# A change to a kernel

A Trainium2 kernel in raw Bass. Each change is traced through the code before it is run; then its result is given, and at the end why.

## The inputs

From the reference program:

~~~python
kernel_name = 'mk_flamingo_gated_d4_seqx_r8_3b4ec9'
~~~

The reference program's inputs, by name, type and shape:

~~~text
x: float32 [4, 512, 128]
ctx_1024: float32 [4, 77, 128]
mask_Bx1xSxS2_ff0: float32 [4, 1, 512, 77]
mask_1x1xSxS2_ik1: int32 [1, 1, 512, 77]
mask_Bx1x1xS2_fk0: float32 [4, 1, 1, 77]
g_xattn: float32 [4]
g_ffn: float32 [4]
L0_xattn_Wq: float32 [128, 128]
L0_xattn_bq: float32 [128]
L0_xattn_Wk: float32 [128, 128]
L0_xattn_bk: float32 [128]
L0_xattn_Wv: float32 [128, 128]
L0_xattn_bv: float32 [128]
L0_xattn_Wo: float32 [128, 128]
L0_xattn_bo: float32 [128]
L0_ffn_w_gate: float32 [352, 128]
L0_ffn_w_up: float32 [352, 128]
L0_ffn_w_down: float32 [128, 352]
L1_xattn_wo_w: float32 [128, 128]
L1_xattn_wo_b: float32 [128]
L1_ffn_router_w: float32 [8, 128]
L1_ffn_router_b: float32 [8]
L1_ffn_w1: float32 [8, 128, 512]
L1_ffn_b1: float32 [8, 512]
L1_ffn_w2: float32 [8, 512, 128]
L1_ffn_b2: float32 [8, 128]
L1_ffn_gamma: float32 [128]
L1_ffn_beta: float32 [128]
L2_xattn_Wq: float32 [8, 8]
L2_xattn_Wk: float32 [8, 8]
L2_xattn_Wv: float32 [8, 8]
L2_xattn_Wo: float32 [128, 128]
L2_xattn_bo: float32 [128]
L2_ffn_weight: float32 [128, 128]
L2_ffn_bias: float32 [128]
L3_xattn_WQ: float32 [128, 128]
L3_xattn_WK: float32 [128, 128]
L3_xattn_WV: float32 [128, 128]
L3_xattn_WO: float32 [128, 128]
L3_ffn_router_w: float32 [16, 128]
L3_ffn_bias: float32 [16]
L3_ffn_gate_w: float32 [16, 128, 128]
L3_ffn_up_w: float32 [16, 128, 128]
L3_ffn_down_w: float32 [16, 128, 128]
L3_ffn_sh_gate_w: float32 [128, 256]
L3_ffn_sh_up_w: float32 [128, 256]
L3_ffn_sh_down_w: float32 [256, 128]
~~~

## The kernel

This version passes the check below. Parts that the changes do not touch are left out, as marked.

~~~python
from contextlib import ExitStack
import numpy as np
import concourse.bass as bass
from concourse import mybir
F32 = mybir.dt.float32
F32R = mybir.dt.float32r
BF16 = mybir.dt.bfloat16
I32 = mybir.dt.int32
ALU = mybir.AluOpType
ACT = mybir.ActivationFunctionType
AX_X = mybir.AxisListType.X
B, S, D = 4, 512, 128
K = 77
H, DH = 16, 8
P = 128
TPB = S // P
T = B * TPB
# ... lines 18 to 26 left out
NG, EPG, TKG, TOPK = 4, 4, 2, 4
NX = NE + 2
CH = [(0, 110), (110, 88), (198, 110)]
RUNS = [(0, 0, 77, 0, 0), (1, 0, 33, 0, 77), (1, 33, 77, 1, 0), (2, 0, 44, 1, 44), (2, 44, 77, 2, 0), (3, 0, 77, 2, 33)]
NCH = 3 * G
VC = 18
NV = 4 * G
PAIRS = [(0, 0), (0, 1), (1, 1), (1, 2)]
ORDER = [(2 * f + i, j) for f in range(2) for i, j in ((0, 0), (0, 1), (1, 0), (1, 1), (0, 2), (1, 2))]
QUADS = [((0, 0, 0), (0, 1, 1), (1, 0, 0), (1, 1, 1)), ((0, 0, 1), (0, 1, 2), (1, 0, 1), (1, 1, 2))]
PTR = 8
def pos_of(g, j): return ORDER.index((g, j))
# ... lines 39 to 45 stand in the diff
    return [(k + 1, u) for u in range(first + 3 * c, min(first + 3 * c + 3, 4 * TPB))] if 0 <= k + 1 < B else []
def quads_with(q): return 4 * (q // NCH) + 2 * (q % NCH // 6) + (1 if q % NCH % 6 in (0, 2) else 2)
KS = 98
SHARED = [NE, NE + 1]
STEPS = [(b, e) for b in (0, 1) for e in SHARED] + [(b, e) for b in (0, 1) for e in range(NE)] \
    + [(b, e) for b in (2, 3) for e in SHARED + list(range(NE))]
NS = len(STEPS)
ROUTE_PARTS = 11
CRING = 4
WEIGHTS_AT = {0: 0, 15: 1, 31: 2, 50: 3}
RESULT_AT = {24: 0, 40: 1, 58: 2}
RESIDUAL_AT = {26: 0, 42: 1, 60: 2}
# ... lines 58 to 72 left out
def program(nc, a, out):
    with ExitStack() as ctx:
# ... lines 75 to 78 left out
        ps = ctx.enter_context(nc.psum_tensor("ps", [P, 8, 512], F32))
# ... lines 80 to 83 left out
        identb = sb("identb", [P, P], BF16)
# ... lines 85 to 110 left out
        mv = sb("mv", [P, T, 2])
        var = sb("var", [P, T])
        nhv = sb("nhv", [P, T])
        nt = sb("nt", [P, T])
        rs = sb("rs", [P, T])
        rd = sb("rd", [P, T])
        nsh = sb("nsh", [P, T])
# ... lines 118 to 205 left out
        dve_chain, act_chain, pool_chain = sem("dve_chain"), sem("act_chain"), sem("pool_chain")
# ... lines 207 to 211 left out
        km_ready, m1_taken, m3_scaled, m3_rows, moe_split, moe_lo = [sem(n) for n in (
            "km_ready", "m1_taken", "m3_scaled", "m3_rows", "moe_split", "moe_lo")]
        stats_ready, xn_ready, rstd_ready, xT_ps, xT_ready = [sem(n) for n in (
            "stats_ready", "xn_ready", "rstd_ready", "xT_ps", "xT_ready")]
# ... lines 216 to 230 left out
            "xlo_done", "rt_ps", "rt_sig", "c_done", "cT_ps", "cT_ready")]
        g3_ps, u3_ps, s3_done, sc_done, a1_done, h_hi, h_lo, x_final, stored = [sem(n) for n in (
            "g3_ps", "u3_ps", "s3_done", "sc_done", "a1_done", "h_hi", "h_lo", "x_final", "stored")]
        hi3_ready = sem("hi3_ready")
        y3_ready, yT3_ps, dw_hi, dw_lo = sem("y3_ready"), sem("yT3_ps"), sem("dw_hi"), sem("dw_lo")
        c_out = [sem(f"c_out{b}") for b in range(B)]
        cb_in = [sem(f"cb_in{r}") for r in range(CRING)]
        hq_scaled, nsh_ready, own_shift = sem("hq_scaled"), sem("nsh_ready"), sem("own_shift")
        inner_ready = sem("inner_ready")
        z_scales, z_scaled, z_steps = sem("z_scales"), sem("z_scaled"), sem("z_steps")
        am_w_part, am_w_ps, am_w_all = sem("am_w_part"), sem("am_w_ps"), sem("am_w_all")
        f3_step, ld_down, ld_ffn1, o_zero = sem("f3_step"), sem("ld_down"), sem("ld_ffn1"), sem("o_zero")
# ... lines 243 to 249 stand in the diff
        def shift_of(m): return own_shift if m in OWN else nsh_ready
        LN_OF = {t: 4 * (t + 1) for t in range(8)}
        block = ctx.enter_context(nc.Block())
        def wq_of(l): return [wp[:, 0, :], ident[:, :], l2w[:, 0, :], wp[:, 6, :]][l]
        def wk_of(l): return [wp[:, 1, :], ident[:, :], l2w[:, 1, :], wp[:, 7, :]][l]
        def wv_of(l): return [wp[:, 2, :], ident[:, :], l2w[:, 2, :], wp[:, 8, :]][l]
        def wo_of(l): return [wp[:, 3, :], wp[:, 4, :], wp[:, 5, :], wp[:, 9, :]][l]
        def linker(eng, chain):
            n = [0]
            def link(ins):
                n[0] += 1
                ins.then_inc(chain, 1)
                eng.wait_ge(chain, n[0])
            return link
        T_LN = [0, 2, 3, 4, 6, 7]
        def nT(t, b): return 4 * T_LN.index(t) + b
# ... lines 266 to 272 left out
        def values_out(eng, l):
# ... lines 274 to 277 left out
            for h, k0, k1, j, r0 in RUNS:
                m, c = PAIRS.index((h // 2, j)), h % 2 * DH
# ... lines 280 to 296 left out
        def _(sp):
# ... lines 298 to 377 left out
            for l in range(L):
                for k in range(-2, B):
# ... lines 380 to 397 left out
                    if k == 0 and l + 1 < L:
                        sp.dma_start(v_parts[l + 1], a["vn"].unsqueeze(1).to_broadcast([P, B, NV * VC])).then_inc(v_fill[l + 1], 16)
# ... lines 400 to 424 left out
        def _(pool):
# ... lines 426 to 432 left out
            def key_rows(n):
# ... lines 434 to 437 left out
                for dst, src in ((kmH, kcH), (kmL, kcL)):
                    last = pool.tensor_tensor(
                        dst[:, n % 2, :].rearrange("p (h k) -> p h k", k=K),
                        src[:, l, b * K:(b + 1) * K].bitcast(F32).unsqueeze(1).to_broadcast([P, HG, K]),
                        groupsel[:, :].unsqueeze(2).to_broadcast([P, HG, K]), ALU.mult)
# ... lines 443 to 456 left out
                    link(pool.tensor_copy(hi[:, (i - 1) % 2, :], m1s[:, :]))
                    pool.tensor_tensor(lo[:, (i - 1) % 2, :], m1s[:, :], hi[:, (i - 1) % 2, :].bitcast(F32), ALU.subtract).then_inc(m1_taken, 1)
                else:
                    pool.tensor_scalar(m2T[:, :], m1s[:, :].bitcast(I32), 0.0, -1e20, ALU.is_equal, ALU.mult).then_inc(m1_taken, 1)
            def last_masks():
                pool.wait_ge(ld_const, 48)
                link(pool.tensor_scalar(m3f[:, :, :], m3f[:, :, :], -1e9 / SCALE[3], None, ALU.mult))
                link(pool.tensor_copy(m3h[:, :, :], m3f[:, :, :]))
                link(pool.tensor_scalar(m3h[:, :, :], m3h[:, :, :].bitcast(F32), pick[:, 0:1], None, ALU.mult))
                pool.tensor_tensor(m3f[:, :, :], m3f[:, :, :], m3h[:, :, :].bitcast(F32), ALU.subtract).then_inc(m3_scaled, 1)
                pool.wait_ge(m3_scaled, 1)
            def mask_rows(n):
                pool.wait_ge(st_ps, NCH * (n - 2))
                pool.wait_ge(rstd_ready, ln_count[0])
                pool.wait_ge(m_split, n - 1)
                pool.tensor_copy(KG[96:98, n % 3, :, :].rearrange("p g (h k) -> p (g h) k", k=K),
                                 m3f[96:98, n % B, :].unsqueeze(1).to_broadcast([2, H, K])).then_inc(m3_rows, 1)
                pool.wait_ge(m3_rows, n - 3 * B + 1)
            def split_experts(hi, lo, n):
                pool.wait_ge(ld_moe, 16 * (2 + n))
                pool.tensor_copy(hi[:, :, :], mst[:, :, :]).then_inc(moe_split, 1)
                pool.wait_ge(moe_split, n + 1)
                pool.tensor_tensor(lo[:, :, :], mst[:, :, :], hi[:, :, :].bitcast(F32),
                                   ALU.subtract).then_inc(moe_lo, 1)
            def split_down(j):
                if j == 0:
                    pool.wait_ge(ld_down, 16)
                    pool.wait_ge(km_ready, N)
                s = slice(6 * j, 6 * j + 6)
                pool.tensor_copy(dwH[:, s, :], dwS[:, s, :]).then_inc(dw_hi, 1)
                pool.wait_ge(dw_hi, j + 1)
                pool.tensor_tensor(dwL[:, s, :], dwS[:, s, :], dwH[:, s, :].bitcast(F32), ALU.subtract).then_inc(dw_lo, 1)
            ln_count = [0]
            def refine(m, nb=1):
                b = m[1]
                s = slice(b * TPB, (b + nb) * TPB)
                v, t, y = nhv[:, s], nt[:, s], rs[:, s]
                ln_count[0] += nb
                pool.wait_ge(stats_ready, LN_ORDER.index(m) + nb)
                for step in range(3):
                    link(pool.tensor_tensor(t, v, y, ALU.mult))
                    link(pool.tensor_tensor(t, t, y, ALU.mult))
                    link(pool.tensor_scalar(t, t, 1.5, None, ALU.add))
                    ins = pool.tensor_tensor(y, y, t, ALU.mult)
                    if step < 2:
                        link(ins)
                ins.then_inc(rstd_ready, nb)
            def shift(m):
                b = m[1]
                s = slice(b * TPB, (b + 1) * TPB)
                pool.wait_ge(rstd_ready, BY_POOL.index(m) + 1)
                link(pool.tensor_tensor(nsh[:, s], mv[:, s, 0], rs[:, s], ALU.mult))
                pool.tensor_scalar(nsh[:, s], nsh[:, s], -1.0, None, ALU.mult).then_inc(nsh_ready, 1)
            def work_of(j):
                v, nb = job_of(j)
                w = [qw[:, i, 0:nb * 16].rearrange("p (b e) -> p b e", e=16) for i in range(2)]
                s = [qs2[:, j % 2, i, 0:nb].unsqueeze(2).to_broadcast([P, nb, 16]) for i in range(2)]
                return v, w, s
            def quantise_begun(j):
                v, w, s = work_of(j)
                pool.wait_ge(z_scales, j + 1)
                if j >= 1:
                    wait_job(pool, j - 1)
                pool.tensor_tensor(w[0], v, s[1], ALU.mult).then_inc(z_scaled, 1)
# ... lines 521 to 526 left out
            def multiply(j):
# ... lines 528 to 530 left out
                pool.tensor_tensor(h, v, hscale[:, j % 2, :].unsqueeze(2).to_broadcast([P, 44, 16]),
# ... lines 532 to 534 left out
            for w in range(3):
                last = pool.tensor_tensor(
                    l2w[:, w, :].rearrange("p (h e) -> p h e", e=DH),
                    l2rep[:, w:w + 1, :].to_broadcast([P, H, DH]),
                    headsel[:, :].unsqueeze(2).to_broadcast([P, H, DH]), ALU.mult)
            last.then_inc(l2w_ready, 1)
            key_rows(1)
            refine((0, 2), 2)
            pool.wait_ge(ld_ident, 16)
            pool.tensor_copy(identb[:, :], ident[:, :]).then_inc(const_set, 1)
            key_rows(2)
            for l in range(L):
                for k in range(-2, B + 1):
# ... lines 548 to 552 left out
                        mask_rows(n + 2)
                    if 0 <= k < B and n + 3 < N:
                        key_rows(n + 3)
                    if 0 <= k + 1 < B:
                        split_maxima(n + 1)
                    if l == 0 and k == 0:
                        for j in range(2):
                            quantise_begun(j)
                            quantise_ended(j)
                    if l == 0 and k in (2, 3):
                        quantise_begun(k + 1)
                        quantise_ended(k + 1)
# ... lines 565 to 572 stand in the diff
                        mask_parts((3, 4, 0, 5)[k + 1])
                    if l == 1 and k == 1:
                        last_masks()
                    if l == 2 and k == 0:
                        split_experts(gH, gL, 0)
                    if l == 2 and k == 1:
                        split_experts(uH, uL, 1)
                    if k >= 1:
                        refine((2 * l + (l > 1) + 1, k - 1))
                        if l == 0:
                            shift((1, k - 1))
                    if l == 3 and 1 <= k <= 3:
                        split_down(k - 1)
# ... lines 586 to 594 stand in the diff
                    for b in (1, 2):
                        refine((7, b))
                        shift((7, b))
                if l == 3:
                    for n, (b, e) in enumerate(STEPS):
                        if e < NE:
                            k = b * NE + e
                            pool.wait_ge(s3_done, n + 1)
                            pool.wait_ge(cb_in[k % CRING], 16 * (k // CRING + 1))
                            pool.tensor_tensor(sg[:, n % 3, :], sg[:, n % 3, :], cb[:, k % CRING, :], ALU.mult).then_inc(sc_done, 1)
        @block.scalar
        def _(act):
# ... lines 607 to 620 left out
            act.dma_start(v_parts[0], a["vn"].unsqueeze(1).to_broadcast([P, B, NV * VC])).then_inc(v_fill[0], 16)
# ... lines 622 to 625 left out
            def normalise_out(m):
                act.wait_ge(shift_of(m), shift_count(m))
                for i in range(m[1] * TPB, (m[1] + 1) * TPB):
                    ins = act.activation(xn[:, i, :], x[:, i, :], ACT.Identity, bias=nsh[:, i:i + 1], scale=rs[:, i:i + 1])
                ins.then_inc(xn_ready, 1)
# ... lines 631 to 650 left out
            def attention(l):
                def xT_one(b):
                    act.wait_ge(xT_ps, nT(2 * l, b) + 1)
                    act.activation(xnT[:, b, :], ps[:, q_bank(l, b), :], ACT.Copy).then_inc(xT_ready, 1)
                def q_one(b):
                    n = l * B + b
                    act.wait_ge(q_ps, n + 1)
                    if n >= 2:
                        act.wait_ge(q_out[n % 2], 32 * (n // 2))
                    act.activation(hiT[:, n % 2, :], ps[:, q_bank(l, b), :], ACT.Identity, bias=bq[:, l:l + 1]).then_inc(q_hi, 1)
# ... lines 661 to 682 left out
                if l >= 1:
                    (ffn0, ffn1, ffn2)[l - 1](xT_one, q_one)
                if l not in HEADS:
                    xT_one(0)
                    q_one(0)
# ... lines 688 to 690 left out
                    xT_one(1)
                    q_one(1)
                if l == 0:
                    kv_out(3)
                    parts_out(1)
                    values_out(act, 0)
                for k in range(-1, last + 1):
                    for c in range(NCH):
                        if c == 0 and 0 <= k and k + 2 < B:
                            xT_one(k + 2)
                        if c == 2 and 0 <= k and k + 2 < B:
                            q_one(k + 2)
                        if 0 <= k < B:
                            weigh(k, c)
                        if c == 7 and 0 <= k + 1 < B:
# ... lines 706 to 711 stand in the diff
                            ffn_weights_out()
                        if c == (6 if k == B else 3) and k >= 2 and l == 0:
                            normalise_out((1, k - 2))
                        if c == 7 and k == B - 1 and l == 0:
                            xqT_out(0)
                        if k == B and l == 0 and c in (2, 6):
                            silu(c // 3)
                            silu(c // 3 + 1)
                        if c == 5 and 1 <= k <= last:
                            attT_out(l * B + k - 1)
                        if c == 9 and 0 <= k < B:
                            sums_out(l * B + k, 0)
                        if c == 1 and 1 <= k <= last:
                            sums_out(l * B + k - 1, 1)
                        if l == 3 and k in (2, 3):
# ... lines 727 to 729 left out
                            if c == (11, 9)[k - 2]:
                                router_out(slice((k - 2) * TPB, (k - 1) * TPB), 2)
# ... lines 732 to 745 left out
            def ffn0(xT_one, q_one):
# ... lines 747 to 751 left out
                for j in range(2, T // 2 + 2):
                    if j in (3, 5):
                        xqT_out((j + 1) // 2)
                    if j in (5, 7):
                        normalise_out((2, j // 2 - 2))
# ... lines 757 to 759 left out
                    if j == 3:
                        normalise_out((1, B - 1))
                    if j in (5, 7):
                        xT_one(j // 2 - 2)
                    if j >= 2:
                        hT_out(2 * j - 4)
                        if j in (5, 7):
                            q_one(j // 2 - 2)
                        hT_out(2 * j - 3)
                normalise_out((2, 2))
            def ffn1(xT_one, q_one):
                def inner_out(b):
                    m = (4, b)
                    act.wait_ge(shift_of(m), shift_count(m))
                    for i in range(b * TPB, (b + 1) * TPB):
                        ins = act.activation(xn[:, i, :], xn[:, i, :], ACT.Identity, bias=nsh[:, i:i + 1], scale=rs[:, i:i + 1])
                    ins.then_inc(inner_ready, 1)
                xT_out(3, 0)
                for b in range(B):
# ... lines 779 to 784 left out
                        if b == 3 and c == 1:
                            inner_out(1)
                    if b + 1 < B:
                        xT_out(3, b + 1)
                    if b == 1:
                        inner_out(0)
                    if b == 2:
                        normalise_out((5, 0))
                        xT_one(0)
                        q_one(0)
                inner_out(2)
                normalise_out((5, 1))
# ... lines 797 to 814 stand in the diff
                def weights_out(b):
                    act.wait_ge(cT_ps, b + 1)
                    if b >= 2:
                        act.wait_ge(c_out[b - 2], 16)
                    act.activation(cT[:, b % 2, :], ps[0:TPB * NE, 6 if b == 0 else 7, 0:P], ACT.Copy).then_inc(cT_ready, 1)
                def hidden_high(n):
                    act.wait_ge(a1_done, n + 1)
                    if n >= 3:
                        act.wait_ge(f3_step, n - 2)
                    act.activation(hH[:, n % 3, :], ps[:, up_bank(n), :], ACT.Copy).then_inc(h_hi, 1)
                def result_out(b):
                    act.wait_ge(f3_step, STEPS.index((b, NE - 1)) + 1)
# ... lines 827 to 830 left out
                for n in range(NS):
# ... lines 832 to 844 left out
                    if n == ROUTER_AT:
                        router_out(slice(2 * TPB, 4 * TPB), 7)
# ... lines 847 to 854 left out
        def _(dve):
# ... lines 856 to 901 left out
            def bias_values():
                dve.wait_ge(v_evac, 1)
                dve.wait_ge(ld_rows, 16)
                dve.tensor_tensor(vs[:, 0:B, :], vs[:, 0:B, :],
                                  rows[0:K, R_BV:R_BV + 1, :].to_broadcast([K, B, D]), ALU.add).then_inc(v_biased, 1)
# ... lines 907 to 917 left out
            def statistics(src, b):
                tiles = range(b * TPB, (b + 1) * TPB)
                s = slice(b * TPB, (b + 1) * TPB)
# ... lines 921 to 923 left out
                for i in tiles:
                    ins = dve.bn_aggr(mv[:, i, :], st[:, i, :])
                link(ins)
                dve.tensor_scalar(nhv[:, s], mv[:, s, 1], EPS, -0.5, ALU.add, ALU.mult)
                link(dve.tensor_scalar(var[:, s], mv[:, s, 1], EPS, None, ALU.add))
                dve.tensor_scalar(rs[:, s].bitcast(I32), var[:, s].bitcast(I32), -0.5, RSQRT_GUESS,
                                  ALU.mult, ALU.add).then_inc(stats_ready, 1)
            def refine_own(m):
                b = m[1]
                v, t, y = [w[:, b * TPB:(b + 1) * TPB] for w in (nhv, nt, rs)]
                dve.wait_ge(stats_ready, LN_ORDER.index(m) + 1)
# ... lines 935 to 938 left out
                if m in SHIFTED:
                    s = slice(b * TPB, (b + 1) * TPB)
                    link(dve.tensor_tensor(nsh[:, s], mv[:, s, 0], rs[:, s], ALU.mult))
                    dve.tensor_scalar(nsh[:, s], nsh[:, s], -1.0, None, ALU.mult).then_inc(own_shift, 1)
            def apply(src, n, b):
                if (n, b) not in OWN:
                    dve.wait_ge(rstd_ready, BY_POOL.index((n, b)) + 1)
                for i in range(b * TPB, (b + 1) * TPB):
                    ins = dve.tensor_scalar(xn[:, i, :], src[:, i, :], mv[:, i, 0:1], rs[:, i:i + 1], ALU.subtract, ALU.mult)
# ... lines 948 to 953 left out
            def quantise_batch(b):
# ... lines 955 to 961 left out
                link(quant_steps(w, v, s[1].unsqueeze(2).to_broadcast([P, 32, 16])))
                dve.tensor_tensor(v, w[0], s[0].unsqueeze(2).to_broadcast([P, 32, 16]), ALU.mult).then_inc(xq_done, 1)
                dve.wait_ge(xq_done, b + 1)
            def normalise(n, h):
# ... lines 966 to 970 left out
                dve.tensor_tensor(att[:, :, 64 * h:64 * h + 64].rearrange("p t (s h d) -> p t s h d", s=4, h=2),
                                  o[:, :, 0:16].rearrange("p (t s) (h d) -> p t s h d", s=4, h=2),
                                  rden[:, h, :, :].rearrange("p (t s) h -> p t s h", s=4).unsqueeze(4).to_broadcast([P, TPB, 4, 2, DH]),
# ... lines 974 to 982 left out
            def compare(src, m):
                v1 = rk1[:, 0:TPB * m * m].rearrange("p (t e j) -> p t e j", e=m, j=m)
                v2 = rk2[:, 0:TPB * m * m].rearrange("p (t e j) -> p t e j", e=m, j=m)
                mine = src.unsqueeze(3).to_broadcast([P, TPB, m, m])
                other = src.unsqueeze(2).to_broadcast([P, TPB, m, m])
                first = low[:, 0:m, 0:m].unsqueeze(1).to_broadcast([P, TPB, m, m])
                return v1, v2, mine, other, first
            def route(b, part):
                ts = slice(b * TPB, (b + 1) * TPB)
                if part == 0:
                    if b == 0:
                        dve.wait_ge(ld_moe, 48)
                    link(dve.tensor_tensor(sel[:, ts, :], sco[:, ts, :], rbias[:, :].unsqueeze(1).to_broadcast([P, TPB, NE]), ALU.add))
# ... lines 996 to 1010 left out
                if part == 2:
                    gb = grk[:, ts, :].unsqueeze(3).to_broadcast([P, TPB, NG, EPG])
# ... lines 1013 to 1038 left out
                if part == 10:
                    dve.tensor_tensor(c, c, norm.unsqueeze(2).to_broadcast([P, TPB, NE]), ALU.mult).then_inc(c_done, 1)
# ... lines 1041 to 1048 left out
            def statistics_piece(src, b, p):
                tiles = range(b * TPB, (b + 1) * TPB)
                s = slice(b * TPB, (b + 1) * TPB)
                if p < 2:
                    for i in tiles[2 * p:2 * p + 2]:
                        ins = dve.bn_stats(st[:, i, :], src[:, i, :])
                    if p == 1:
                        link(ins)
                if p == 2:
                    for i in tiles:
                        ins = dve.bn_aggr(mv[:, i, :], st[:, i, :])
                    link(ins)
                if p == 3:
                    dve.tensor_scalar(nhv[:, s], mv[:, s, 1], EPS, -0.5, ALU.add, ALU.mult)
# ... lines 1063 to 1080 stand in the diff
                    dve.wait_ge(f0_ps, b + 1)
                    dve.scalar_tensor_tensor(out=xs, in0=ps[:, 6 + b % 2, :].rearrange("p (t d) -> p t d", d=D),
                                             scalar=tg[:, 4:5], in1=xs, op0=ALU.mult, op1=ALU.add).then_inc(f0_done, 1)
# ... lines 1084 to 1091 stand in the diff
                    dve.wait_ge(f1_ps, b + 1)
                    dve.tensor_tensor(yb[:, :, :], ps[:, 4 + b % 2, :].rearrange("p (t d) -> p t d", d=D),
                                      rows[:, R_B2, :].unsqueeze(1).to_broadcast([P, TPB, D]), ALU.add).then_inc(f1_read, 1)
                    dve.wait_ge(f1_read, b + 1)
                if p == 1:
                    link(dve.tensor_tensor(xn[:, s, :], xn[:, s, :], yb[:, :, :], ALU.add))
                if 2 <= p <= 5:
                    statistics_piece(xn, b, p - 2)
            def piece_of_ffn1(b, p):
                s = slice(b * TPB, (b + 1) * TPB)
                if p == 0:
                    dve.wait_ge(inner_ready, b + 1)
                    link(dve.tensor_tensor(xn[:, s, :], xn[:, s, :], rows[:, R_GAM, :].unsqueeze(1).to_broadcast([P, TPB, D]), ALU.mult))
                if p == 1:
                    link(dve.tensor_tensor(xn[:, s, :], xn[:, s, :], rows[:, R_BET, :].unsqueeze(1).to_broadcast([P, TPB, D]), ALU.add))
                if p == 2:
                    link(dve.scalar_tensor_tensor(out=x[:, s, :], in0=xn[:, s, :], scalar=tg[:, 5:6], in1=x[:, s, :], op0=ALU.mult, op1=ALU.add))
                if 3 <= p <= 6:
                    statistics_piece(x, b, p - 3)
            def last_of_ffn2(p):
                b = B - 1
                xs = x[:, b * TPB:(b + 1) * TPB, :]
                if p == 0:
                    dve.wait_ge(f2_ps, B)
                    dve.scalar_tensor_tensor(out=y8[:, :, :], in0=ps[:, 6 + b % 2, :].rearrange("p (t d) -> p t d", d=D), scalar=am[:, 6:7],
                                             in1=rows[:, R_FB2, :].unsqueeze(1).to_broadcast([P, TPB, D]), op0=ALU.mult, op1=ALU.add).then_inc(f2_read, 1)
                    dve.wait_ge(f2_read, B)
                if p == 1:
# ... lines 1120 to 1127 stand in the diff
                if j >= 3:
                    dve.wait_ge(hqT_ps, 2 * j - 4)
                dve.tensor_tensor(h, ps[:, 2:4, 0:FI], fsg[:, :, :], ALU.mult).then_inc(h_done, 1)
                dve.wait_ge(h_done, j + 1)
                if j >= 2:
                    dve.wait_ge(hq_done, j - 1)
                link(dve.tensor_reduce(hscale[:, j % 2, :], h.rearrange("p t (n e) -> p (t n) e", e=16), AX_X, ALU.max,
                                       apply_absolute_value=True))
            def rounded(j):
                v = fh[:, j % 3, :, :].rearrange("p t (n e) -> p (t n) e", e=16)
                w = [qh[:, j % 2, i, :].rearrange("p (b e) -> p b e", e=16) for i in range(2)]
                link(quant_scales(hscale[:, j % 2, :], qs[:, 1, :]))
                quant_steps(w, v, qs[:, 1, :].unsqueeze(2).to_broadcast([P, 44, 16])).then_inc(hq_scaled, 1)
# ... lines 1141 to 1149 left out
            def attention(l):
# ... lines 1151 to 1166 left out
                def residual_read(b):
# ... lines 1168 to 1171 left out
                    bo = rows[:, (R_BO0, R_BO1, R_BO2)[l], :].unsqueeze(1).to_broadcast([P, TPB, D])
# ... lines 1173 to 1182 left out
                def after(k, c):
# ... lines 1184 to 1189 left out
                    if k == 3 and l == 3:
                        if c == 0:
                            scores_out(slice(0, TPB))
# ... lines 1193 to 1285 left out
            def ffn1(q_rest, maximum):
                def inner_sum(b):
                    s = slice(b * TPB, (b + 1) * TPB)
                    y = ps[:, 4 + b % 2, :].rearrange("p (t d) -> p t d", d=D)
                    dve.wait_ge(f1_ps, b + 1)
                    dve.tensor_tensor(yb[:, :, :], y, rows[:, R_B2, :].unsqueeze(1).to_broadcast([P, TPB, D]), ALU.add).then_inc(f1_read, 1)
# ... lines 1292 to 1294 left out
                    if (4, b) in OWN:
                        refine_own((4, b))
                def residual(b):
                    s = slice(b * TPB, (b + 1) * TPB)
                    dve.wait_ge(inner_ready, b + 1)
                    g = rows[:, R_GAM, :].unsqueeze(1).to_broadcast([P, TPB, D])
                    be = rows[:, R_BET, :].unsqueeze(1).to_broadcast([P, TPB, D])
                    link(dve.tensor_tensor(xn[:, s, :], xn[:, s, :], g, ALU.mult))
                    link(dve.tensor_tensor(xn[:, s, :], xn[:, s, :], be, ALU.add))
                    link(dve.scalar_tensor_tensor(out=x[:, s, :], in0=xn[:, s, :], scalar=tg[:, 5:6], in1=x[:, s, :], op0=ALU.mult, op1=ALU.add))
                    next_input(3, b)
                    if (5, b) in OWN:
                        refine_own((5, b))
                inner_sum(0)
                residual(0)
                inner_sum(1)
                inner_sum(2)
                q_rest(0)
                residual(1)
                for u in range(4 * TPB):
# ... lines 1315 to 1321 stand in the diff
            def ffn2(q_rest, maximum):
                dve.tensor_reduce(am[:, 0:1], am[:, 8:8 + B], AX_X, ALU.max).then_inc(am_part, 1)
                dve.wait_ge(am_ps, 1)
                link(dve.tensor_reduce(am[:, 2:3], ps[:, 3, 0:P], AX_X, ALU.max))
                amax_to_scale(am[:, 2:3], am[:, 4:5], am[:, 0:1])
                link(dve.tensor_tensor(am[:, 6:7], am[:, 0:1], am[:, 12:13], ALU.mult))
                def residual(b):
                    xs = x[:, b * TPB:(b + 1) * TPB, :]
                    y = ps[:, 6 + b % 2, :].rearrange("p (t d) -> p t d", d=D)
                    fb = rows[:, R_FB2, :].unsqueeze(1).to_broadcast([P, TPB, D])
                    dve.wait_ge(f2_ps, b + 1)
                    dve.scalar_tensor_tensor(out=y8[:, :, :], in0=y, scalar=am[:, 6:7], in1=fb, op0=ALU.mult, op1=ALU.add).then_inc(f2_read, 1)
# ... lines 1334 to 1336 left out
                    if (7, b) in OWN:
# ... lines 1338 to 1340 left out
                        dve.wait_ge(x8T_ps, b)
                    quant8(xn[:, b * TPB:(b + 1) * TPB, :].rearrange("p t d -> p (t d)"),
                           x8b[:, :, :].rearrange("p t d -> p (t d)"), am[:, 4:5], S).then_inc(x8_done, 1)
                    dve.wait_ge(x8_done, b + 1)
                quantised(0)
                quantised(1)
                residual(0)
                quantised(2)
                residual(1)
                q_rest(0)
                quantised(3)
# ... lines 1352 to 1358 stand in the diff
                    xs = x[:, b * TPB:(b + 1) * TPB, :]
                    dve.wait_ge(yT3_ps, b + 1)
                    dve.scalar_tensor_tensor(out=xs, in0=ps[:, 7, :].rearrange("p (t d) -> p t d", d=D),
                                             scalar=tg[:, 7:8], in1=xs, op0=ALU.mult, op1=ALU.add).then_inc(x_final, 1)
                def hidden_low(n):
                    dve.wait_ge(h_hi, n + 1)
                    if n >= 3:
                        dve.wait_ge(f3_step, n - 2)
                    dve.tensor_tensor(hL[:, n % 3, :], ps[:, up_bank(n), :], hH[:, n % 3, :].bitcast(F32), ALU.subtract).then_inc(h_lo, 1)
                for n, (b, e) in enumerate(STEPS):
                    if e < NE:
# ... lines 1370 to 1378 left out
                    if n == 1:
                        scores_out(slice(TPB, 2 * TPB))
# ... lines 1381 to 1388 left out
                    if n == ROUTER_AT + 1:
                        scores_out(slice(2 * TPB, 4 * TPB))
# ... lines 1391 to 1410 left out
        def _(pe):
# ... lines 1412 to 1448 left out
                             cmb[:, b * TPB:(b + 1) * TPB, :].rearrange("p t e -> p (t e)"), ident[:, :]).then_inc(cT_ps, 1)
            def turn_sums(n, h):
                pe.wait_ge(o_out, 2 * n + h + 1)
                if n == B - 1 and h == 0:
                    pe.wait_ge(exp_done, NCH * n + NCH - 1)
                if n == 2 * B and h == 0:
                    pe.wait_ge(am_w_all, 1)
                if h == 1:
                    pe.wait_ge(att_done, 2 * n + 1)
                elif n >= 1:
                    pe.wait_ge(y_done, n)
# ... lines 1460 to 1465 stand in the diff
                    ins = pe.transpose(ps[:, tail_bank(n, 1), i * P:(i + 1) * P], att[:, i, :], ident[:, :])
                ins.then_inc(attT_ps, 1)
            def project(n):
                pe.wait_ge(attT_ready, n + 1)
                for i in range(TPB):
                    ins = pe.matmul(ps[:, tail_bank(n, 1), i * D:(i + 1) * D], attT[:, i * P:(i + 1) * P], wo_of(n // B), start=True, stop=True)
                ins.then_inc(y_ps, 1)
            def attention(l):
                def turn_input(b):
                    n = l * B + b
                    pe.wait_ge(xn_ready, 4 * (2 * l) + b + 1)
                    if b == 1:
                        pe.wait_ge(q_lo, n)
                    elif b >= 2:
                        pe.wait_ge(mT_ready, n - 1)
                    for k in range(TPB):
                        ins = pe.transpose(ps[:, q_bank(l, b), k * P:(k + 1) * P], xn[:, b * TPB + k, :], ident[:, :])
                    ins.then_inc(xT_ps, 1)
                def queries(b):
                    pe.wait_ge(xT_ready, nT(2 * l, b) + 1)
                    pe.matmul(ps[:, q_bank(l, b), :], wq_of(l), xnT[:, b, :], start=True, stop=True).then_inc(q_ps, 1)
                def scores(b, i, g):
                    n = l * B + b
                    u = n * 4 * TPB + i * G + g
                    q = slice(i * P, (i + 1) * P)
# ... lines 1491 to 1531 left out
                def turned_scores(b, c):
# ... lines 1533 to 1539 left out
                    o, r = ps[0:w, 4 + q % 2, :], slice(r0, r0 + w)
# ... lines 1541 to 1548 left out
                def weighted_sums(b, f, s):
# ... lines 1550 to 1555 left out
                    for i, t, j in QUADS[s]:
                        g, p0 = 2 * f + i, 32 * (2 * i + t)
                        q = n * NCH + pos_of(g, j)
                        pe.matmul(ps[p0:p0 + VC, 6 + f, :], VN[:, n % 3, g * 4 + PAIRS.index((t, j)), :], PT[:, q % PTR, :],
                                  start=s == 0, stop=s == 1, skip_group_check=True).then_inc(pv_done, 1)
                if l >= 1:
                    (ffn0, ffn1, ffn2)[l - 1](turn_input, queries, scores)
                if l not in HEADS:
                    turn_input(0)
                    queries(0)
# ... lines 1566 to 1568 left out
                    turn_input(1)
                    queries(1)
# ... lines 1571 to 1574 left out
                    pe.wait_ge(ones_set, 1)
                    pe.wait_ge(const_set, 5)
                    pe.wait_ge(o_zero, 2)
                for k in range(-1, B + (l < 3)):
                    if l == 1 and k == 0:
                        pe.wait_ge(f0_done, B)
                    if l == 2 and k == 0:
                        pe.wait_ge(f1_read, B)
                    if l == 3 and k == 0:
                        pe.wait_ge(f2_read, B)
                    for c in range(NCH):
                        if c == 0 and 0 <= k and k + 2 < B:
# ... lines 1587 to 1592 stand in the diff
                            turned_scores(k, c)
                        if c == 0 and k >= 1:
                            weighted_sums(k - 1, 1, 1)
                        if c in (5, 7, 11) and 0 <= k < B:
                            weighted_sums(k, c // 11, c // 7 % 2 * (c < 11))
                        if c == 2 and k >= 1:
                            turn_sums(l * B + k - 1, 1)
                        if c == 4 and k >= 1:
                            att_transposed(l * B + k - 1)
                        if c == 4 and k == 0 and l == 2:
                            pe.wait_ge(am_w_part, 1)
                            pe.transpose(ps[:, 3, 0:P], am[:, 1:2].to_broadcast([P, P]), ident[:, :]).then_inc(am_w_ps, 1)
# ... lines 1605 to 1640 left out
            def up(i):
                b, q = i // TPB, slice(i % TPB * P, (i % TPB + 1) * P)
# ... lines 1643 to 1649 left out
            def ffn0(turn_input, queries, scores):
# ... lines 1651 to 1670 left out
                for j in range(2, T // 2 + 2):
# ... lines 1672 to 1676 left out
                    if j in (5, 7):
                        turn_input(j // 2 - 2)
# ... lines 1679 to 1682 left out
                    if j >= 2:
# ... lines 1684 to 1686 left out
                        if j in (5, 7):
                            queries(j // 2 - 2)
# ... lines 1689 to 1693 left out
            def ffn1(turn_input, queries, scores):
# ... lines 1695 to 1704 left out
                xn_transposed(3, 0)
                for b in range(B):
                    pe.wait_ge(xT_ready, nT(3, b) + 1)
                    for c in range(4):
                        if 4 * b + c >= 2:
                            pe.wait_ge(h1_ready, 4 * b + c - 1)
                        pe.matmul(ps[:, h1_bank(c), :], w1s[:, c * P:(c + 1) * P], xnT[:, b, :], start=True, stop=True).then_inc(h1_ps, 1)
                    if b + 1 < B:
                        xn_transposed(3, b + 1)
                    second(b)
                    if b == 2:
                        turn_input(0)
# ... lines 1717 to 1725 stand in the diff
                pe.transpose(ps[:, 5, 0:64].bitcast(BF16), w8b[:, :], identb[:, :]).then_inc(w8T_ps, 1)
                pe.wait_ge(am_part, 1)
# ... lines 1728 to 1753 stand in the diff
                    hi, lo = in_of(b)
                    if n == 0:
                        pe.wait_ge(moe_lo, 2)
                        pe.wait_ge(max_done, 4 * TPB * N)
                        pe.wait_ge(exp_done, NCH * N - 1)
                    if n == 1:
                        pe.wait_ge(rt_sig, 2)
                    if n == 2:
                        pe.wait_ge(att_done, 2 * N - 1)
                    g, u = ps[:, n % 2, :], ps[:, up_bank(n), :]
                    if n >= 2:
                        pe.wait_ge(s3_done, n - 1)
# ... lines 1766 to 1838 left out
def layout(i):
# ... lines 1840 to 1849 left out
    for h, k0, k1, j, r0 in RUNS:
        for g in range(G):
            vn[r0:r0 + k1 - k0, g * 4 + PAIRS.index((h // 2, j)), 2 * DH + h % 2] = 1
# ... lines 1853 to 1899 left out
~~~

## The check

Each version is built for the chip and then run in the instruction-level simulator with its race detector on. The run must end, and the outputs must be finite and agree with the reference within bounds. A version can fail by a data race, a semaphore race, a deadlock, NaN or inf, wrong values, a read of memory that it has not written, or a refusal by the build. The simulator fills memory that was never written with NaN and refuses most reads of bytes that still belong to an earlier tile.

## Change 1, to the kernel above

~~~diff
--- before.py
+++ after.py
@@ -39,7 +39,7 @@
 HEADS = (1, 2, 3)
 def units_of(l, k, c):
     if l in HEADS and k == -1:
-        return [(1, u) for u in range(3 * c - 24, min(3 * c - 21, 10))] if c >= 8 else []
+        return [(1, u) for u in (range(2) if c == 6 else range(3 * c - 22, min(3 * c - 19, 10)) if c >= 8 else ())]
     if k == -1 and c > 5:
         return [(1, u) for u in (range(2) if c == 6 else range(2 * c - 14, 2 * c - 12) if c > 7 else ())]
     first = 10 if k == 0 else 0
@@ -243,7 +243,7 @@
         LN_ORDER = [(n, b) for n in range(4) for b in range(B)] \
             + [(4, 0), (5, 0), (4, 1), (4, 2), (5, 1), (4, 3), (5, 2), (5, 3)] \
             + [(n, b) for n in range(6, 9) for b in range(B)]
-        OWN = [(0, 0), (0, 1), (4, 0), (5, 0)] + [(2, b) for b in range(B)] + [(7, 0), (7, 3)]
+        OWN = [(0, 0), (0, 1), (4, 0), (5, 0)] + [(2, 0), (2, 1), (7, 0)]
         SHIFTED = [(n, b) for n in (1, 2) for b in range(B)] + LN_ORDER[4 * B:6 * B] + [(7, b) for b in range(B)]
         BY_POOL = [m for m in LN_ORDER if m not in OWN]
         def shift_count(m): return [k for k in SHIFTED if (k in OWN) == (m in OWN)].index(m) + 1
@@ -565,8 +565,11 @@
                     if l == 0 and k == B:
                         multiply(0)
                     if l == 2 and k == -1:
-                        refine((5, B - 1))
-                        shift((5, B - 1))
+                        refine((5, 2))
+                        shift((5, 2))
+                    if l >= 1 and k == -1:
+                        refine((2 * l + (l > 1), B - 1))
+                        shift((2 * l + (l > 1), B - 1))
                     if l == 0 and k in (-1, 1, 3):
                         mask_parts((k + 1) // 2)
                     if l == 1 and k in (-1, 0, 2):
@@ -586,9 +589,11 @@
                 if l == 0:
                     for j in range(1, T // 2):
                         multiply(j)
+                    refine((2, 2))
+                    shift((2, 2))
                 if l == 1:
                     for m in LN_ORDER[4 * B:6 * B]:
-                        if m not in OWN and m != (5, B - 1):
+                        if m not in OWN and m not in ((5, 2), (5, B - 1)):
                             refine(m)
                             shift(m)
                 if l == 2:
@@ -706,6 +711,8 @@
                             maxima_out(k + 1)
                             if l == 0 and k == -1:
                                 maxima_in(act, 0, (2, 3))
+                        if c == 8 and k == -1 and l == 2:
+                            normalise_out((5, 2))
                         if c == 8 and k == 0 and l >= 1:
                             normalise_out((2 * l + (l > 1), 3))
                         if c == 3 and k == B - 1 and l == 0:
@@ -797,18 +804,20 @@
                 xT_one(1)
                 q_one(1)
                 inner_out(3)
-                normalise_out((5, 2))
             def ffn2(xT_one, q_one):
                 act.wait_ge(w8T_ps, 1)
                 act.activation(w8T[:, :], ps[:, 5, 0:64].bitcast(BF16), ACT.Copy).then_inc(w8T_ready, 1)
                 for b in range(B):
+                    if b >= 2:
+                        xT_one(b - 2)
+                    if b == 2:
+                        q_one(0)
                     act.wait_ge(x8T_ps, b + 1)
                     if b >= 2:
                         act.wait_ge(f2_ps, b - 1)
                     act.activation(x8T[:, b % 2, :], ps[:, 4, 0:256].bitcast(BF16), ACT.Copy).then_inc(x8T_ready, 1)
-                    if b >= 2:
-                        xT_one(b - 2)
-                        q_one(b - 2)
+                    if b == 3:
+                        q_one(1)
                     if b >= 1:
                         normalise_out((7, b - 1))
             def ffn3():
@@ -1063,18 +1072,6 @@
                     link(dve.tensor_scalar(var[:, s], mv[:, s, 1], EPS, None, ALU.add))
                     dve.tensor_scalar(rs[:, s].bitcast(I32), var[:, s].bitcast(I32), -0.5, RSQRT_GUESS,
                                       ALU.mult, ALU.add).then_inc(stats_ready, 1)
-            def root_piece(m, p):
-                s = slice(m[1] * TPB, (m[1] + 1) * TPB)
-                v, t, y = nhv[:, s], nt[:, s], rs[:, s]
-                if p == 0:
-                    dve.wait_ge(stats_ready, LN_ORDER.index(m) + 1)
-                if p < 3:
-                    link(dve.tensor_tensor(t, v, y, ALU.mult))
-                    link(dve.tensor_tensor(t, t, y, ALU.mult))
-                    link(dve.scalar_tensor_tensor(out=y, in0=t, scalar=1.5, in1=y, op0=ALU.add, op1=ALU.mult))
-                if p == 3:
-                    link(dve.tensor_tensor(nsh[:, s], mv[:, s, 0], rs[:, s], ALU.mult))
-                    dve.tensor_scalar(nsh[:, s], nsh[:, s], -1.0, None, ALU.mult).then_inc(own_shift, 1)
             def piece_of_ffn0(b, p):
                 xs = x[:, b * TPB:(b + 1) * TPB, :]
                 if p == 0:
@@ -1084,8 +1081,6 @@
                     dve.wait_ge(f0_done, b + 1)
                 if 1 <= p <= 4:
                     statistics_piece(x, b, p - 1)
-                if 5 <= p <= 8:
-                    root_piece((2, b), p - 5)
             def piece_of_inner_sum(b, p):
                 s = slice(b * TPB, (b + 1) * TPB)
                 if p == 0:
@@ -1120,8 +1115,6 @@
                     link(dve.scalar_tensor_tensor(out=xs, in0=y8[:, :, :], scalar=tg[:, 6:7], in1=xs, op0=ALU.mult, op1=ALU.add))
                 if 2 <= p <= 5:
                     statistics_piece(x, b, p - 2)
-                if 6 <= p <= 9:
-                    root_piece((7, b), p - 6)
             def product(j):
                 h = fh[:, j % 3, :, :]
                 dve.wait_ge(silu_done, 2 * j + 2)
@@ -1315,7 +1308,7 @@
                     maximum(0, u // G, u % G)
                     if u < 6:
                         piece_of_inner_sum(B - 1, u)
-                    if u == 8:
+                    if u == 10:
                         q_rest(1)
                     if 6 <= u <= 12:
                         piece_of_ffn1(2, u - 6)
@@ -1352,7 +1345,7 @@
                 residual(2)
                 for u in range(4 * TPB):
                     maximum(0, u // G, u % G)
-                    if u == 5:
+                    if u == 4:
                         q_rest(1)
             def ffn3():
                 def residual(b):
@@ -1460,6 +1453,9 @@
                 for i in range(TPB):
                     ins = pe.transpose(ps[:, tail_bank(n, h), i * P:i * P + 114], o_sb[0:114, h, i * P:(i + 1) * P], ident[0:114, 0:114])
                 ins.then_inc(oT_ps, 1)
+            def fill(count):
+                for _ in range(count):
+                    pe.matmul(ps[:, 3, :].rearrange("p (a b) -> p a b", b=P), identb[:, :], identb[:, :].unsqueeze(1).to_broadcast([P, 4, P]), start=True, stop=True)
             def att_transposed(n):
                 pe.wait_ge(att_done, 2 * n + 2)
                 for i in range(TPB):
@@ -1587,6 +1583,8 @@
                             turn_input(k + 2)
                         for b, u in units_of(l, k, c):
                             scores(b, u // G, u % G)
+                            if k == -1 and l != 1:
+                                fill(2 if l == 3 else 1)
                         if c == 2 and 0 <= k and k + 2 < B:
                             queries(k + 2)
                         if 0 <= k < B:
@@ -1717,9 +1715,10 @@
                         queries(0)
                 for u in range(4 * TPB):
                     scores(0, u // G, u % G)
-                    if u == 3:
+                    fill(1)
+                    if u == 6:
                         turn_input(1)
-                    if u == 5:
+                    if u == 8:
                         queries(1)
             def ffn2(turn_input, queries, scores):
                 pe.wait_ge(w8_done, 1)
@@ -1728,26 +1727,27 @@
                 pe.transpose(ps[:, 3, 0:P], am[:, 0:1].to_broadcast([P, P]), ident[:, :]).then_inc(am_ps, 1)
                 pe.wait_ge(w8T_ready, 1)
                 for b in range(B):
+                    if b >= 2:
+                        turn_input(b - 2)
+                    if b == 2:
+                        queries(0)
                     pe.wait_ge(x8_done, b + 1)
                     if b >= 1:
                         pe.wait_ge(x8T_ready, b)
                     for i in range(TPB):
                         ins = pe.transpose(ps[:, 4, i * 64:(i + 1) * 64].bitcast(BF16), x8b[:, i, :], identb[:, :])
                     ins.then_inc(x8T_ps, 1)
+                    if b == 3:
+                        queries(1)
                     pe.wait_ge(x8T_ready, b + 1)
                     if b >= 2:
                         pe.wait_ge(f2_read, b - 1)
                     for i in range(TPB):
                         ins = pe.matmul(ps[:, 6 + b % 2, i * D:(i + 1) * D], x8T[:, b % 2, i * P:(i + 1) * P], w8T[:, :], start=True, stop=True)
                     ins.then_inc(f2_ps, 1)
-                    if b == 2:
-                        turn_input(0)
-                        queries(0)
-                turn_input(1)
                 for u in range(4 * TPB):
                     scores(0, u // G, u % G)
-                    if u == 2:
-                        queries(1)
+                    fill(1)
             def ffn3():
                 def gate_up(n, b, e):
                     pe.wait_ge(xlo_done, b + 1)
~~~

### Trace

1. Hunks in order.
- `units_of`: at k == -1 for l in HEADS, the batch-1 score units are spread differently over c.
- `OWN` loses (2,2), (2,3), (7,3), so `BY_POOL`, `shift_count`, `rstd_ready`, `nsh_ready` and `own_shift` change.
- Pool, k == -1: refine and shift of (5,2) at l == 2, and of (2,3), (5,3), (7,3) at l = 1, 2, 3.
- Pool, tail of l == 0: refine and shift (2,2). Tail of l == 1 skips (5,2).
- Act: `normalise_out((5, 2))` moves from ffn1 to l == 2, k == -1, c == 8.
- Act ffn2: `xT_one` and `q_one` are reordered round the `x8T` copy.
- DVE: `root_piece` and both calls are removed. `q_rest(1)` moves to u == 10 (ffn1) and u == 4 (ffn2).
- PE: new `fill` writes all of PSUM bank 3 from `identb`; it is called after scores at k == -1 (l = 0, 2, 3) and in ffn1 and ffn2.
- PE ffn1: `turn_input(1)` at u == 6, `queries(1)` at u == 8. PE ffn2: both move into the b loop.

2. Are the units still covered? Old: c=8 gives 0-2, c=9 3-5, c=10 6-8, c=11 9. New: c=6 gives 0,1, c=8 `range(2,5)`, c=9 5-7, c=10 8,9, c=11 `range(11,10)`, empty. Units 0 to 9 appear once each, in order, and `first = 10` continues at k == 0.

3. Does the pool's order match `BY_POOL`? New list: (0,2),(0,3),(1,0..3),(2,2),(2,3),(3,0..3),(4,1),(4,2),(5,1),(4,3),(5,2),(5,3),(6,0..3),(7,1),(7,2),(7,3),(8,0..3). Pool code: `refine((0, 2), 2)`; l=0, k=1..4 gives (1,0..3); tail (2,2); l=1, k=-1 gives (2,3), then (3,·); tail (4,1),(4,2),(5,1),(4,3); l=2, k=-1 (5,2),(5,3), then 2·2+1+1 = 6; tail (7,1),(7,2); l=3, k=-1 (7,3), then (8,·). The orders agree, so `shift` waiting `BY_POOL.index(m) + 1` names its own refine.

4. Shift counts. Non-own members of `SHIFTED`: (1,0..3) 1-4, (2,2) 5, (2,3) 6, (4,1) 7, (4,2) 8, (5,1) 9, (4,3) 10, (5,2) 11, (5,3) 12, (7,1..3) 13-15. The pool increments `nsh_ready` in that sequence. Own: (2,0),(2,1),(4,0),(5,0),(7,0), counts 1-5. `root_piece` took its `stats_ready` wait and its `own_shift` increments with it; `refine` waits `stats_ready` at `LN_ORDER.index(m) + 1` for the same statistics, a count that the last DVE instruction of the statistics raises. Whether DVE still calls `refine_own((2, 2))` unconditionally lies in left-out lines of ffn0.

5. Can the new pool waits deadlock? `refine((2, 2))` follows `multiply(7)`; act reaches `normalise_out((2, 2))` after its whole j loop, so nothing `multiply` needs from act sits behind it. `refine((2, 3))` at l=1, k=-1 needs the batch-3 statistics; act consumes it at k == 0, c == 8. The pool's `split_maxima(n + 1)` for k = -1 precedes it, and that for k = 0 follows it, so DVE must issue those statistics before it needs the batch-1 split; the placement of `piece_of_ffn0` is left out. At l=2 the old code already had (5,3) at this spot. At l=3, `mask_rows` waits `rstd_ready >= ln_count[0]`, counting the pool's own earlier refines, which is always met.

6. `xn_ready` order with the moved normalise. Act issues (5,0), (5,1) in ffn1, (5,2) at k=-1, c=8, and (5,3) at k=0, c=8. PE's `turn_input(2)` at k=0, c=0 waits 16+2+1 = 19, the same rank as before. (5,2) overwrites `xn` of batch 2 after `nsh_ready >= 11`, behind DVE's statistics, which follow DVE's last read of that `xn`.

7. ffn2 reorder, PE against act. PE b=2: `turn_input(0)` waits `xn_ready` for (7,0), which act issues at b=1 after its `x8T` copy. `queries(0)` waits `xT_ready`, from `xT_one(0)` at act b=2. Act's `q_one(0)` then waits `q_ps`, then `x8T_ps >= 3`; PE follows the same order. PE b=3: `turn_input(1)` waits `q_lo >= 13`, from DVE `q_rest(0)`, which precedes `quantised(3)`; it needs only `q_hi` from act b=2. It also needs (7,1): DVE `residual(1)` waits `f2_ps >= 2`, the pool refines, act normalises at b=2. Then bank-4 transposes, `queries(1)`, the wait on `x8T_ready >= 4`; act runs `xT_one(1)`, the copy, `q_one(1)`. No cycle forms. `q_bank` is left out, so its relation to banks 3 and 4 cannot be settled.

8. Is `fill` legal? The output [P,4,128] fp32 is 512 columns, one 2 KiB bank, the limit the Trainium skill, "PSUM — Partial Sum Buffer", states for one matmul. Both operands are bf16 SBUF, and dim 0 is the partition. The moving operand has a step-0 dim; the Trainium skill does not say whether a plain matmul accepts it, and this stays open.

9. Is `identb` written before the first `fill`? Pool writes it with `.then_inc(const_set, 1)`. PE has `pe.wait_ge(const_set, 5)` before the k loop of attention, and the first `fill` is at l=0, k=-1, inside that loop. That line orders the read, given the new read is in layer 0.

10. Who else touches bank 3? The same skill page says two engines on one bank and quadrant at once collide, and `fill` covers all quadrants.
- ffn2: DVE reads `ps[:, 3, 0:P]` after `am_ps`, links, and later raises `x8_done`. PE waits `x8_done >= 4` before the scores loop, so every `fill` follows the read.
- l=2, k=0, c=4: the transpose into bank 3 comes after the k=-1 fills. Matmuls complete in program order, by the Trainium skill, "TensorE: Matmul & The Clock Gate". Its reader meets the next `fill` only in ffn2, after layer 2's tail waits.
- `product(j)` for j >= 1 reads `ps[:, 2:4, 0:FI]` in ffn0; layer 1 is excluded from `fill` by `l != 1`, and ffn0 has none.
- ffn1: `h1_bank(c)` may include 3; act's reads end before `second(3)`, whose wait is left out. f1 results use banks 4 and 5.
- Attention: turned scores use 4 and 5, sums 6 and 7. The banks of `scores`, `q_bank` and `tail_bank` are left out, as is layer 0's key and value projection. `parts_out(1)` and `kv_out(3)` on act precede the k loop; `fill` at l=0 starts at c=6.
- `fill` carries no semaphore, so a later DVE or act write to bank 3 needs a later PE increment; scores and turned scores supply those.

11. ffn1 shifts. `turn_input(1)` at u=6 needs (5,1) and `q_lo` from `q_rest(0)`, both before DVE's u loop. `q_rest(1)` at u=10 needs `queries(1)` at PE u=8, issued before `scores` unit 9, which `maximum` 10 trails. Act's `inner_out(3)` follows `q_one(1)` and needs statistics (4,3) from u < 6; `piece_of_ffn1(2, 0)` waits `inner_ready >= 3`, raised earlier. In ffn2, `q_rest(1)` at u=4 needs `queries(1)`, already issued in the b loop. The batch-1 scores now at c=6 depend on waits inside `scores`, left out.

12. Weighing. The printed lines show consistent counts on `rstd_ready`, `nsh_ready`, `own_shift` and `xn_ready`, and no wait cycle. The riskiest new access is `fill` on bank 3; its printed conflict, DVE's `am` read, is closed by `pe.wait_ge(x8_done, b + 1)`. A race on bank 3 with an unprinted reader at l=0 or in ffn1 ranks first among possible faults, a deadlock on the pool's k=-1 refines second. Neither follows from printed lines, so the forecast is a pass.

Verdict before the run: it passes the check (chance of passing: 62 in 100).

### Result

The version failed with a data race.

~~~text
RaceCondition: Serialization hazard (Pool instruction with Q7 core 6 reading SBUF partitions 96-111 then Pool instruction with Q7 core 0 reading SBUF partitions 96-111): the earlier instruction is Pool instruction #435 and engine Pool is only synchronized with Pool instructions through #434 when the current instruction issues; two Q7 cores both reading, or both writing, the same 16 SBUF partitions at the same time can corrupt data and hang the Pool engine (seen on trn2 hardware). Make the Pool engine wait for the earlier instruction's completion before it issues the current one.
Earlier instruction:
I-1527 :  PL TensorScalarPtr wait:S[pool_chain]>=309 out=[dt.float32@nsh_set+12:[[16, 128], [1, 4]]] in=[dt.float32@nsh_set+12:[[16, 128], [1, 4]], -1] op0=AluOpType.mult reverse0=False op1=AluOpType.bypass reverse1=False apply_transpose=False is_tensor_scalar_addr=False is_scalar_tensor_tensor=False is_tensor_tensor_scan=False negate_second_output=False  update:S[nsh_ready]++1
Current instruction:
I-1531 :  PL TensorCopy wait:S[m_split]>=13 out=[dt.float32r@KG_set+357280:[[3696, 2], [1, 1232]]] in=[dt.float32@m3f_set+29722:[[308, 2], [0, 16], [1, 77]]]  update:S[m3_rows]++1
~~~

## Trying a fix

The earlier instruction, #435, is the last one of `shift((7, 3))`: `nsh` at +12, columns 12 to 15, raising `nsh_ready`. The current one is the copy in `mask_rows(14)`: `m_split` >= 13 is n - 1, and 29722 = 96 * 308 + 2 * 77 is row 14 % 4 of `m3f`. The change's `shift((2 * l + (l > 1), B - 1))` runs at l=3, k=-1, just before `mask_rows(n + 2)` at k=0. The copy starts at partition 96, so core 0 serves partitions 96-111, which core 6 serves in the shift. Its waits on `st_ps`, `rstd_ready` and `m_split` leave out the shift's last instruction; Pool is synchronized through #434 only. Pool must wait for `nsh_ready`. Placed inside `shift`, the wait covers every printed call and needs no case by layer.

~~~diff
--- before.py
+++ after.py
@@ -508,4 +508,5 @@
                 link(pool.tensor_tensor(nsh[:, s], mv[:, s, 0], rs[:, s], ALU.mult))
                 pool.tensor_scalar(nsh[:, s], nsh[:, s], -1.0, None, ALU.mult).then_inc(nsh_ready, 1)
+                pool.wait_ge(nsh_ready, shift_count(m))
             def work_of(j):
                 v, nb = job_of(j)
~~~

`shift_count((7, 3))` is 15, the fifteenth increment that Pool itself makes, so the new wait ends with #435 and the copy follows it. Every other shift waits for its own increment in the same order, so no cycle can form and no count changes. The remaining risk is a second fault that the stop hid: layer 3's `fill(2)` on bank 3, or later accesses whose banks are left out. Earlier layers ran past their fills, which favours a pass. Chance of passing: 83 in 100.

The patched version passed the check.

The run confirms the missing wait and shows no second fault in the simulator; the patched version was not run on a chip. The patch cures the fault, but adds more order than needed: `shift` is called fifteen times, the message names one, and the other fourteen also hold back the next Pool instruction until they finish. That overlap is given up. No run tested the change's hunks one at a time.

## Why change 1 failed

The message gives the rule: two Q7 cores must not both read, or both write, the same 16 partitions at once, even in different tensors. The Trainium skill, "GPSIMD Engine Reference", says consecutive Pool instructions are no barrier. Before the change, DVE's `root_piece` did (7,3), so no Pool `shift` stood here. Whether the cores meet on a chip depends on timing.

The trace in hindsight. Step 5 stood on the spot: "At l=3, `mask_rows` waits `rstd_ready >= ln_count[0]`, counting the pool's own earlier refines, which is always met." It read the wait only as a deadlock question and did not ask why the pool waits on its own semaphore before a copy on partitions `96:98` that uses nothing from `refine`. Step 3 placed (7,3) at l = 3, k = -1, but no step set the end of the new `shift`, which has `.then_inc(nsh_ready, 1)` and no `link`, against that copy.

The counts of steps 2 to 4 recount correctly. Step 10 is wrong that "`fill` at l=0 starts at c=6": at l = 0, k = -1 and c up to 5, `units_of` falls through to its last line and returns batch-0 units 0 to 15, so `fill` starts at c = 0. This did not decide the result. The two faults ranked in step 12, `fill` on bank 3 and a deadlock on the k = -1 refines, did not appear: the patched version keeps both pieces of code and passes in the simulator.

To carry over. When a change adds work to the Pool stream, compare the start partitions of its operands with those of the Pool instructions before and after it. The cores are counted from the start partition, so where the starts differ, two cores can serve the same 16 partitions. Where both read, or both write, them, the earlier instruction must then have completed before Pool issues the later one. A Pool wait on Pool's own semaphore ahead of an instruction that starts at another partition can mark such a place. Check that the waits there also cover the completion of new work put in front of it, and add one where they do not.
